# A change to a kernel

A Trainium2 kernel in raw Bass. Each change is traced through the code before it is run; then its result is given, and at the end why.

## The inputs

From the reference program:

~~~python
kernel_name = 'mk_lm_tower_d1_tok_ids1024_r4_4e2a29'
~~~

The reference program's inputs, by name, type and shape:

~~~text
x: int32 [4, 512]
L0_tok_weight: float32 [256, 50257]
L0_tok_bias: float32 [256]
L0_attn_x_r: float32 [1, 1, 256]
L0_attn_x_w: float32 [1, 1, 256]
L0_attn_x_k: float32 [1, 1, 256]
L0_attn_x_v: float32 [1, 1, 256]
L0_attn_x_a: float32 [1, 1, 256]
L0_attn_x_g: float32 [1, 1, 256]
L0_attn_w0: float32 [1, 1, 256]
L0_attn_w1: float32 [256, 64]
L0_attn_w2: float32 [64, 256]
L0_attn_a0: float32 [1, 1, 256]
L0_attn_a1: float32 [256, 64]
L0_attn_a2: float32 [64, 256]
L0_attn_v0: float32 [1, 1, 256]
L0_attn_v1: float32 [256, 32]
L0_attn_v2: float32 [32, 256]
L0_attn_g1: float32 [256, 128]
L0_attn_g2: float32 [128, 256]
L0_attn_k_k: float32 [1, 1, 256]
L0_attn_k_a: float32 [1, 1, 256]
L0_attn_r_k: float32 [4, 64]
L0_attn_Wr: float32 [256, 256]
L0_attn_Wk: float32 [256, 256]
L0_attn_Wv: float32 [256, 256]
L0_attn_Wo: float32 [256, 256]
L0_attn_ln_w: float32 [256]
L0_attn_ln_b: float32 [256]
L0_ffn_w_red: float32 [256, 16]
L0_ffn_wg: float32 [8, 16]
L0_ffn_W1: float32 [8, 256, 512]
L0_ffn_b1: float32 [8, 512]
L0_ffn_W2: float32 [8, 512, 256]
L0_ffn_b2: float32 [8, 256]
~~~

## The kernel

This version passes the check below. Parts that the changes do not touch are left out, as marked.

~~~python
import functools
from contextlib import ExitStack
import concourse.bass as bass
from concourse import mybir
F32 = mybir.dt.float32
U32 = mybir.dt.uint32
ALU = mybir.AluOpType
ACT = mybir.ActivationFunctionType
AX = mybir.AxisListType
B, T, C = 4, 512, 256
H, HS = 4, 64
L = 32
TILES = T // L
CH = 2
SLABS = TILES // CH
BLK = CH * B
NT = BLK * L
UN = CH * H
GR = 2 * H
SL = CH * L
E, HID, G = 8, 512, 16
HC = HID // 128
FT = 4
FN = FT * 128
WB, XB = 4, 8
ROUTE = """scan start place place2 rank rank_int slot_int slot blk ej esum_0 score_0 tot_b place_b more place2_b tiles rank_b end rank_int_b base slot_int_b both slot_b both2 blk_b sel_1 ej_b sel_2 passed owner owner2 esum score spare""".split()
SORTED = TILES + E - 1
DECAY = -0.6065306597126334
LIFT, LN2 = 20, 0.6931471805599453
LN_EPS, GN_EPS, KEY_LEAST = 1e-5, 0.00064, 1e-24
ORDER = """E.norm:3 E.turn:3 E.fold:3 E.mean:3
Q.X0:0 F.xn:2 P.norm:1 O.red:-1 Q.T0:0 P.v:1 Q.X1:0 P.lv:1 Q.T1:0 P.lwa:1 F.xT:2 O.yn:-1 N.st:-2 R.M:-2
Q.X2:0 P.vga:1 F.xx:2 Q.T2:0 P.key:1 P.wup:1 Q.W0:0 O.zT:-1 P.lg:1 E.out:1 N.rs:-2 Q.X3:0 P.cum:1 P.vc:1 N.lm:-2 P.decay:1 N.xn:-2
Q.T3:0 P.rt:1 Q.A0:0 P.kP:1 P.ar:1 P.tokk:1 P.bP:1 Q.S0:0 P.k:2 P.M:1 F.stats:3 F.rstd:3 P.q:1 O.out:-1
Q.W1:0 P.g:1 O.add:-1 Q.A1:0 P.tokb:1 P.masks:1 Q.S1:0 O.sq:0 P.r:2 """.split()
LAST = """Q.X0:7 U.1a:7 O.red:6 Q.T0:7 O.yn:6 U.1b:7 Q.X1:7 N.st:5 U.1c:7 N.rs:5 N.lm:5 Q.T1:7 Q.W0:7 Q.X2:7 O.zT:6 N.xn:5 R.M:5 Q.T2:7 O.half:6 Q.X3:7 O.out:6 Q.T3:7
R.M:6 O.add:6 U.1e:7 Q.A0:7 R.P:7 R.A:7 Q.S0:7 U.1h:7 N.st:6 N.rs:6 R.G0:7 N.lm:6 Q.W1:7 R.G1:7 U.1k:7 R.E:7 Q.A1:7 U.1m:7 R.G2:7 R.F:7 Q.S1:7 O.sq:7 R.S0:7 O.red:7 R.G3:7 R.S1:7 N.xn:6
R.S2:7 R.H0:7 R.H1:7 O.yn:7 O.zT:7 R.H2:7 R.H3:7 O.out:7 R.S3:7 R.M:7 O.add:7 N.st:7 N.rs:7""".split()
GROUPS = [(0, 4), (4, 8), (8, 12), (12, 14), (14, 16)]
EARLIER = 14
CHOICES = {1: (0, 0, 4), 3: (1, 4, 8), 5: (2, 8, 12), 6: (3, 12, 14), 7: (4, 14, 16)}
MIXES = ["x_k", "x_r", "x_v", "x_w", "x_a", "x_g"]
HEADED = ["k_k", "k_a", "a0"]
CONSTS = [("ident", 128), ("ones_bd", 128), ("tri", B * SL), ("within", 2 * L), ("pairs", L), ("eye", L), ("low", 4 * L), ("iota", E),
          ("before", 128), ("tile_rows", TILES), ("tile_no", SORTED), ("slots", 128), ("row_no", TILES), ("spare_no", SORTED), ("mixes", 2 * len(MIXES)), ("headed", 2 * len(HEADED)), ("r_k_of", H),
          ("ln_rows", 2 * C), ("expert_of", E), ("tile_less", SORTED)]
def routed(step):
    return ROUTE.index(step) + 1
def turns():
    steps = [(step[:step.index(":")], int(step[step.index(":") + 1:])) for step in ORDER]
    least, most = min(ahead for _, ahead in steps), max(ahead for _, ahead in steps)
    for turn in range(-most, SLABS - 1):
        for step, ahead in steps:
            if 0 <= turn + ahead < SLABS:
                yield step, turn + ahead
    for step in LAST:
        yield step[:step.index(":")], int(step[step.index(":") + 1:])
def build(nc, table, tokens, tok_bias, consts, W, w1, w2, a1, a2, v1, v2, g1, g2, w_red, wg, W1, W2, b2, kept, out):
    ctx = ExitStack()
    with ctx:
        def sem(name):
            return ctx.enter_context(nc.semaphore(name))
        at = [0]
        WORDS = 52000
        arena = ctx.enter_context(nc.sbuf_tensor("arena", [128, WORDS], F32))
        def carve(*dims):
            n = 1
            for d in dims:
                n *= d
            flat = arena[:, at[0]:at[0] + n]
            at[0] += n
            assert at[0] <= WORDS, at[0]
            if len(dims) == 1:
                return flat
            names = "abcdef"[:len(dims)]
            return flat.rearrange(f"p ({' '.join(names)}) -> p {' '.join(names)}",
                                  **{k: d for k, d in zip(names[:-1], dims[:-1])})
        res = xn2 = carve(TILES, C)
        cst = {}
# ... lines 80 to 85 left out
        less_k_a, less_mean, vmean, less_least, lifted_least = carve(2), carve(CH), carve(UN), carve(1), carve(1)
        ln_w, ln_b = cst["ln_rows"][:, 0:C], cst["ln_rows"][:, C:2 * C]
        stats = carve(CH, 6)
        stats2 = carve(TILES, 6)
        moments, moments2 = carve(CH, 2), carve(TILES, 2)
        stdev, rstd = carve(CH), carve(CH)
        stdev2, rstd2, less_mean2 = carve(TILES), carve(TILES), carve(TILES)
        eps_ln, eps_gn, lift = carve(1), carve(1), carve(1)
        ids = carve(TILES).bitcast(U32)
        zero_row = carve(C)
        ident = cst["ident"]
        wo_sb = carve(2, C + E)
        shared = at[0]
# ... lines 99 to 101 left out
        w2_sb, a2_sb, v2_sb, g2_sb = carve(C), carve(C), carve(C), carve(C)
        xn = carve(CH, C)
        xT = carve(2, CH + 1, B * L)
        xx = carve(2, NT).rearrange("p a (b t) -> p a b t", b=BLK)
        mix = [carve(2, NT) for _ in range(3)]
        low_v, low_w, low_a, low_g = carve(NT), carve(NT), carve(NT), carve(NT)
        r, k, kk, ksq, iclr, inv, t1, bn, rk = (carve(GR * SL) for _ in range(9))
        invp, kP, bP = (carve(GR * SL) for _ in range(3))
        prod = [carve(2, B, SL + 1) for _ in range(2)]
        ar = [carve(2, CH, B, 2 * L) for _ in range(2)]
        state = carve(B, 2, HS)
        v, v2nd, vgate, sig_w, gate, rtv = (carve(CH, C) for _ in range(6))
        vsum, rt = carve(UN), carve(UN)
        vc, gw, qg = ([carve(CH, C) for _ in range(2)] for _ in range(3))
        n_b, m_k = ([carve(UN, 2 * L) for _ in range(2)] for _ in range(2))
        k_tok, b_tok = ([carve(UN, HS) for _ in range(2)] for _ in range(2))
        tu = [carve(2, UN, L) for _ in range(2)]
        y_t = carve(UN, L)
        w_s, sa = carve(C), carve(C)
        ysq, yn, z = carve(CH, C), carve(CH, C), carve(CH, C)
        yvar, yrs = carve(UN), carve(UN)
        zT = carve(2, NT)
        attn_end = at[0]
        woT = carve(2, 2, 128)
# ... lines 126 to 154 left out
        ps = ctx.enter_context(nc.psum_tensor("ps", [128, 8, 512], F32))
        names = """wg_sum wg_inv fold_ps fold_ok route_ps top_ok route consts_in bias_in wk_in wr_in weights_in ids_in rows_in0 rows_in1 rows_in zeroed m_half w_half s_half biased res_ok stats1_ok
        mom1_ok sd1_ok rstd1_ok lessm_ok xn_ok xT_ps xT_carry xT_ok xx_ok mix_ok k_ps kk_ok sq_ok r_ps v_ps v_ok lv_ps lv_ok
        vd_ok lwa_ps la_ok vga_ps a_ok t1_ok vg_ok vs_ok v2_ok wup_ps sig_ok lg_ps g_ps g_ok cum_ps invp_ok nrm_ps nmax_ok
        lnk_ok key_ok rk_ok ar_ok rt_ps rt_ok kP_ok bP_ok tokk_ps tokk_ok tokb_ps tokb_ok vsum_ok vmean_ok vc_ok rtv_ok
        rtvb_ok m_ps nb_ok t0_ok u_ok x_ps x_ok t_ps t_ok w_ps w_ok sa_ps sa_ok s_ps y_ps s_ok0 s_sum s_ok1 ysq_ok yvar_ok
# ... lines 161 to 167 left out
        def after(engine, name, n, most=None):
            if n > 0:
                engine.wait_ge(s[name], n if most is None else min(n, most))
        def quarter(b):
            return slice(L * b, L * b + L)
        def half(e):
            return slice(HS * e, HS * e + HS)
        def by_group(x):
            return x.rearrange("p (g c t) -> p g c t", g=GR, c=CH)
        def pair(x, h2):
            return x[:, h2 * NT:(h2 + 1) * NT]
        def chunk(x, h2, c):
            return x[:, h2 * NT + c * 128:h2 * NT + (c + 1) * 128]
        def flat(x):
            return x.rearrange("p a b -> p (a b)")
        def per_unit(x):
            return x.rearrange("p c (h i) -> p (c h) i", h=H)
        @block.sync
        def _(sp):
# ... lines 187 to 200 left out
            def keep(i):
                of = kept[1 + i * CH * 128:1 + (i + 1) * CH * 128, :].rearrange("(c p) (w x) -> p c w x", p=128, w=2)
                sp.wait_ge(s["slab_ok"], i + 1)
                sp.dma_start(of[:, :, 1, :], res[:, i * CH:(i + 1) * CH, :]).then_inc(s["res_kept"], 16)
                sp.wait_ge(s["xn2_ok"], i + 1)
                sp.dma_start(of[:, :, 0, :], xn_last if i == SLABS - 1 else xn2[:, i * CH:(i + 1) * CH, :]).then_inc(s["xn2_kept"], 16)
            sp.wait_ge(s["rows_in1"], 16 * CH)
            for e in range(E):
# ... lines 209 to 212 left out
            def load_w(q):
                if q >= WB:
                    sp.wait_ge(s["pre_ok"], q - WB + 1)
                elif q >= 2:
                    sp.wait_ge(s[f"xs_in{q - 2}"], 16)
                e = sp.value_load(owner[0:1, q:q + 1], min_val=0, max_val=E - 1)
                sp.dma_start(W1_s[q % WB], W1[bass.ds(e, 1)].rearrange("e p x -> (e p) x")).then_inc(s[f"w1_in{q % WB}"], 16)
# ... lines 220 to 225 left out
        def _(pool):
            P = nc.gpsimd
            pool.dma_start(ids, tokens[:, :]).then_inc(s["ids_in"], 16)
            pool.wait_ge(s["ids_in"], 16)
            for t in range(TILES):
                pool.indirect_dma_start(out=res[:, t, :], out_offset=None, in_=table[:, :],
                                        in_offset=bass.IndirectOffsetOnAxis(ap=ids[:, t:t + 1], axis=0)
                                        ).then_inc(s[f"rows_in{t // CH}" if t < 2 * CH else "rows_in"], 16)
            pool.wait_ge(s["consts_in"], 16)
            pool.wait_ge(s["bias_in"], 16)
            def emit(step, i):
# ... lines 237 to 252 left out
                elif step == "P.vc":
                    pool.wait_ge(s["vmean_ok"], n)
                    P.tensor_tensor(per_unit(vc[par]), per_unit(v2nd), vmean.unsqueeze(2).broadcast_to([128, UN, HS]), ALU.subtract).then_inc(s["vc_ok"], 1)
                elif step == "P.q":
                    pool.wait_ge(s["rt_ok"], n)
                    P.tensor_tensor(per_unit(rtv), per_unit(v2nd), rt.unsqueeze(2).broadcast_to([128, UN, HS]), ALU.mult).then_inc(s["rtv_ok"], 1)
                    pool.wait_ge(s["rtv_ok"], n)
                    P.tensor_tensor(rtv, rtv, ln_b.unsqueeze(1).broadcast_to([128, CH, C]), ALU.add).then_inc(s["rtvb_ok"], 1)
                    pool.wait_ge(s["rtvb_ok"], n)
                    pool.wait_ge(s["g_ok"], n)
                    last = P.tensor_tensor(qg[par], rtv, gate, ALU.mult)
                    if i == SLABS - 1:
                        last.then_inc(s["qg_ok"], 1)
                elif step == "O.yn" and i < SLABS - 1:
                    pool.wait_ge(s["yn_ok"], n)
                    P.tensor_tensor(yn, yn, gw[par], ALU.mult).then_inc(s["yg_ok"], 1)
                    pool.wait_ge(s["yg_ok"], n)
                    P.tensor_tensor(z, yn, qg[par], ALU.add).then_inc(s["z_ok"], 1)
                elif step[:3] == "R.G":
                    g = int(step[3:])
# ... lines 273 to 283 left out
            def fetch(q):
                pool.indirect_dma_start(out=x_s[q % XB].rearrange("p w x -> p (w x)"), out_offset=None, in_=kept[:, :],
                                        in_offset=bass.IndirectOffsetOnAxis(ap=rows_u[:, q:q + 1], axis=0)
                                        ).then_inc(s[f"xs_in{q % XB}"], 16)
# ... lines 288 to 300 left out
        def _(act):
            A = nc.scalar
# ... lines 303 to 305 left out
            def emit(step, i):
                n, par = i + 1, i % 2
                if step == "F.rstd":
# ... lines 309 to 311 left out
                    A.activation(std1[:, i * CH:(i + 1) * CH], stdev[:, 0:CH], ACT.Exp, scale=0.5)
                    A.activation(rstd[:, 0:CH], stdev[:, 0:CH], ACT.Exp, scale=-0.5).then_inc(s["rstd1_ok"], 1)
                elif step == "F.xn":
                    act.wait_ge(s["lessm_ok"], n)
# ... lines 316 to 318 left out
                elif step == "F.xT":
                    after(act, "mix_ok", 6 * i)
                    A.copy(xT[:, :, 0, :], xT[:, :, CH, :]).then_inc(s["xT_carry"], 1)
                    act.wait_ge(s["xT_carry"], n)
                    act.wait_ge(s["xT_ps"], n)
                    A.copy(xT[:, :, 1:CH + 1, :], ps[:, 0, :].rearrange("p (a c t) -> p a c t", a=2, c=CH)).then_inc(s["xT_ok"], 1)
                elif step == "P.k":
                    act.wait_ge(s["k_ps"], n)
# ... lines 327 to 365 left out
                elif step == "P.g":
                    act.wait_ge(s["g_ps"], n)
                    A.copy(flat(gate), ps[:, 0, :]).then_inc(s["g_ok"], 1)
                elif step == "P.decay":
                    act.wait_ge(s["cum_ps"], n)
# ... lines 371 to 382 left out
                elif step == "P.rt":
                    act.wait_ge(s["rt_ps"], n)
                    after(act, "rtv_ok", i)
                    for c in range(CH):
                        A.activation(from_x[:, i * CH + c, :], ps[:, 1, 16 + c * E:16 + (c + 1) * E], ACT.Identity, scale=std1[:, i * CH + c:i * CH + c + 1])
                    A.copy(rt, ps[:, 1, 0:UN]).then_inc(s["rt_ok"], 1)
                elif step == "P.tokk":
                    act.wait_ge(s["tokk_ps"], n)
# ... lines 391 to 448 left out
                elif step == "O.zT":
                    act.wait_ge(s["zT_ps"], n)
                    A.copy(flat(zT), ps[:, 0 if i >= SLABS - 2 else 7, :]).then_inc(s["zT_ok"], 1)
            for step, i in turns():
                emit(step, i)
# ... lines 454 to 461 left out
            def copy_x(q):
                b = q % 2
                act.wait_ge(s["xsT_ps"], q + 1)
                if q >= 2:
                    act.wait_ge(s["h_ps"], q - 1)
                nc.scalar.copy(x_sT[b], ps[:, b, 0:256].rearrange("p (a t) -> p a t", a=2)).then_inc(s["xsT_ok"], 1)
            def gelu_h(q):
                act.wait_ge(s["pre_ok"], q + 1)
                nc.scalar.activation(hT[q % 2], h_pre[q % 2], ACT.Gelu).then_inc(s["act_ok"], 1)
# ... lines 471 to 479 left out
        def _(dve):
            V = nc.vector
# ... lines 482 to 504 left out
            def wanted_by(g):
                first, past = GROUPS[g]
                V.scalar_tensor_tensor(out=wanted[:, first:past], in0=cst["slots"].unsqueeze(1).broadcast_to([128, past - first, 128]), scalar=128.0,
                                       in1=place_of[:, first:past].unsqueeze(2).broadcast_to([128, past - first, 128]), op0=ALU.mult, op1=ALU.is_equal)
            def slots_by(g):
                first, past = GROUPS[g]
                return V.tensor_tensor(at_slot[:, first:past], cst["slots"].unsqueeze(1).broadcast_to([128, past - first, 128]),
                                       slot_f[:, first:past].unsqueeze(2).broadcast_to([128, past - first, 128]), ALU.is_equal)
            def mixed(j):
                for p in range(2):
                    last = V.scalar_tensor_tensor(out=mix[j % 3][:, p, :], in0=xx[:, p].rearrange("p b t -> p (b t)"),
                                                  scalar=mixed_by[MIXES[j]][:, p:p + 1],
                                                  in1=xT[:, p, 1:CH + 1, :].rearrange("p c t -> p (c t)"),
                                                  op0=ALU.mult, op1=ALU.add)
                return last
            def emit(step, i):
                n, par = i + 1, i % 2
                t_m, u_m = tu[par][:, 0], tu[par][:, 1]
                if step == "F.stats":
                    dve.wait_ge(*((s["rows_in"], 16 * (TILES - 2 * CH)) if i > 1 else (s[f"rows_in{i}"], 16 * CH)))
                    V.tensor_tensor(xn, res[:, i * CH:(i + 1) * CH, :], bias_rows.unsqueeze(1).broadcast_to([128, CH, C]), ALU.add).then_inc(s["biased"], 1)
                    dve.wait_ge(s["biased"], n)
                    for c in range(CH):
# ... lines 528 to 533 left out
                elif step == "F.xn":
                    dve.wait_ge(s["rstd1_ok"], n)
                    V.scalar_tensor_tensor(out=less_mean, in0=moments[:, 0:CH, 0], scalar=-1.0, in1=rstd[:, 0:CH], op0=ALU.mult, op1=ALU.mult).then_inc(s["lessm_ok"], 1)
                elif step == "F.xx":
                    dve.wait_ge(s["xT_ok"], n)
                    xb = xT.rearrange("p a c (b t) -> p a (c b) t", t=L)
                    V.tensor_tensor(xx[:, :, :, 1:L], xb[:, :, B:B + BLK, 0:L - 1], xb[:, :, B:B + BLK, 1:L], ALU.subtract)
                    V.tensor_tensor(xx[:, :, :, 0:1], xb[:, :, 0:BLK, L - 1:L], xb[:, :, B:B + BLK, 0:1], ALU.subtract).then_inc(s["xx_ok"], 1)
                    dve.wait_ge(s["xx_ok"], n)
                    mixed(0).then_inc(s["mix_ok"], 1)
# ... lines 544 to 570 left out
                elif step == "P.kP":
                    dve.wait_ge(s["invp_ok"], n)
                    V.tensor_tensor(kP, k, invp, ALU.mult).then_inc(s["kP_ok"], 1)
                elif step == "P.bP":
                    V.tensor_tensor(bP, bn, invp, ALU.mult).then_inc(s["bP_ok"], 1)
                elif step == "P.vc":
                    dve.wait_ge(s["v2_ok"], n)
# ... lines 578 to 638 left out
                elif step == "O.yn":
# ... lines 640 to 642 left out
                    if i == SLABS - 1:
                        dve.wait_ge(s["yn_ok"], n)
                        dve.wait_ge(s["qg_ok"], 1)
                        V.tensor_tensor(yn, yn, gw[par], ALU.mult).then_inc(s["yg_ok"], 1)
                        dve.wait_ge(s["yg_ok"], n)
                        V.tensor_tensor(z, yn, qg[par], ALU.add).then_inc(s["z_ok"], 1)
                elif step == "O.out":
                    rows = slice(i * CH, (i + 1) * CH)
# ... lines 651 to 695 left out
                elif step == "R.A":
                    dve.wait_ge(s["route_ps"], 1)
                    dve.wait_ge(s["ffn_set"], 2)
                    dve.wait_ge(s["res_ok"], SLABS)
                    dve.wait_ge(s["g_ok"], SLABS)
                    dve.wait_ge(s["tokb_ok"], SLABS)
                    rows = slice(0, EARLIER)
# ... lines 703 to 736 left out
                elif step[:3] == "R.G":
                    g = int(step[3:])
                    dve.wait_ge(s["route"], routed("ej"))
                    wanted_by(g)
                    slots_by(g).then_inc(s["mask_ok"], 1)
                elif step == "E.norm" and i == 0:
                    dve.wait_ge(s["ffn_in"], 32)
                    V.tensor_tensor(wgsq[0:E, :], wg_sb[0:E, :], wg_sb[0:E, :], ALU.mult).then_inc(s["wg_sum"], 1)
# ... lines 745 to 747 left out
                    V.tensor_scalar(wgs[0:E, 1:2], wgs[0:E, 0:1], 1e-8, None, ALU.max).then_inc(s["wg_sum"], 1)
                elif step == "E.turn" and i == 0:
                    dve.wait_ge(s["wg_inv"], 2)
                    V.tensor_scalar(wgn[0:E, :], wg_sb[0:E, :], wgs[0:E, 2:3], None, ALU.mult).then_inc(s["wgn_ok"], 1)
                elif step == "E.mean" and i == 0:
                    dve.wait_ge(s["fold_ps"], 3)
                    V.scalar_tensor_tensor(out=wl, in0=ps[:, 5, 0:E].unsqueeze(1).broadcast_to([128, 2, E]), scalar=-1.0 / C, in1=wl,
# ... lines 755 to 757 left out
            def done(step):
                dve.wait_ge(s["route"], routed(step))
# ... lines 760 to 763 left out
            V.tensor_tensor(place_e[:, late], ps[:, 3, 0:CH * E].rearrange("p (t e) -> p t e", e=E), last_count.unsqueeze(1).broadcast_to([128, CH, E]),
                            ALU.add).then_inc(s["route"], 1)
            emit("N.lm", SLABS - 1)
            done("tot_b")
            V.tensor_tensor(more, cst["tile_rows"].unsqueeze(1).broadcast_to([128, E, TILES]), total_e.unsqueeze(2).broadcast_to([128, E, TILES]),
# ... lines 769 to 812 left out
            V.tensor_scalar(owner_f, owner_f, float(E - 1), None, ALU.min).then_inc(s["route"], 1)
            done("owner2")
            V.tensor_copy(owner, owner_f).then_inc(s["owner_u"], 1)
            dve.wait_ge(s["exp_ok"], 2)
            V.reduce_sum(esum[:, late], ex[:, late], axis=AX.X).then_inc(s["route"], 1)
            done("esum")
            V.reciprocal(score[:, late], esum[:, late]).then_inc(s["route"], 1)
            done("score")
            V.tensor_tensor(score_at[:, late], at_slot[:, late], score[:, late].unsqueeze(2).broadcast_to([128, CH, 128]), ALU.mult).then_inc(s["sel_ok"], 1)
            dve.wait_ge(s["route_ps"], 4)
            V.tensor_copy(rows_u, ps[:, 5, 0:SORTED]).then_inc(s["lists_ok"], 1)
            V.scalar_tensor_tensor(out=spare_f, in0=ps[:, 5, 0:SORTED], scalar=0.0, in1=cst["spare_no"], op0=ALU.is_equal, op1=ALU.mult).then_inc(s["route"], 1)
            done("spare")
            V.tensor_tensor(out_u, ps[:, 5, 0:SORTED], spare_f, ALU.add).then_inc(s["lists_ok"], 1)
            dve.wait_ge(s["route_ps"], 6)
            V.tensor_copy(row_score, ps[:, 4, 0:SORTED]).then_inc(s["lists_ok"], 1)
            def pre(q):
                b = q % 2
                dve.wait_ge(s["h_ps"], q + 1)
                V.tensor_tensor(h_pre[b], ps[:, 2 + b, :].rearrange("p (m t) -> p m t", m=HC),
                                W1_s[q % WB][:, 2 * HID:2 * HID + HC].unsqueeze(2).broadcast_to([128, HC, 128]), ALU.add).then_inc(s["pre_ok"], 1)
            def result(q):
                b = q % 2
                e = dve.value_load(owner[0:1, q:q + 1], min_val=0, max_val=E - 1)
                dve.wait_ge(s["o2_ps"], q + 1)
                V.tensor_tensor(o_b[b], ps[:, 6 + b, 0:C], b2_sb[:, bass.ds(e * C, C)], ALU.add).then_inc(s["ob_ok"], 1)
                dve.wait_ge(s["ob_ok"], q + 1)
                if q >= 2:
                    dve.wait_ge(s[f"o_out{b}"], 16 * (q // 2))
                V.scalar_tensor_tensor(out=o_s[b], in0=o_b[b], scalar=row_score[:, q:q + 1], in1=x_s[q % XB][:, 1, :], op0=ALU.mult,
                                       op1=ALU.add).then_inc(s["o2_ok"], 1)
            dve.wait_ge(s["b2_in"], 16)
            dve.wait_ge(s["lists_ok"], 3)
            pre(0)
            for q in range(SORTED):
                if q + 1 < SORTED:
                    pre(q + 1)
                result(q)
        @block.tensor
        def _(pe):
            pe.wait_ge(s["consts_in"], 16)
            pe.wait_ge(s["zeroed"], 1)
            mul = functools.partial(nc.tensor.matmul, skip_group_check=True)
            tri_1 = cst["tri"].rearrange("p (b x) -> p b x", b=B)[:, :, 0:L]
            r_k_of = cst["r_k_of"]
            def unit(n):
                pe.wait_ge(s["g_ok"], SLABS)
                for _ in range(n):
                    mul(ps[:, 0, 0:C], ident, ln_w, start=True, stop=True)
            def output(at, c):
                for kt in range(2):
                    last = mul(ps[:, at + c, 0:C + E], zT[:, kt, c * 128:(c + 1) * 128], wo_sb[:, kt, :], start=kt == 0, stop=kt == 1)
                return last
            def places(g, bank, at, made):
                for t in range(*GROUPS[g]):
                    last = mul(ps[:, bank, at:at + 128], wanted[:, t], made[:, t], start=t == 0, stop=t == TILES - 1)
                return last
            def headed(w, src, bank):
                for h2 in range(2):
                    for kt in range(2):
                        last = mul(pair(ps[:, bank, :], h2), w[:, kt, h2 * 128:(h2 + 1) * 128], src[:, kt, :], start=kt == 0, stop=kt == 1)
                return last
            def by_token(w, src, bank):
                for c in range(CH):
                    for kt in range(2):
                        last = mul(ps[:, bank, c * C:(c + 1) * C], src[:, kt, c * 128:(c + 1) * 128], w[:, kt, :], start=kt == 0, stop=kt == 1)
                return last
            def up_by_token(w, src, bank, rows):
                for c in range(CH):
                    last = mul(ps[:, bank, c * C:(c + 1) * C], src[0:rows, c * 128:(c + 1) * 128], w[0:rows, :], start=True, stop=True)
                return last
            def to_tokens(src, bank):
                for c in range(CH):
                    for h2 in range(2):
                        last = nc.tensor.transpose(ps[:, bank, c * C + h2 * 128:c * C + (h2 + 1) * 128], chunk(src, h2, c), ident)
                return last
            def emit(step, i):
                n, par = i + 1, i % 2
                t_m, u_m = tu[par][:, 0], tu[par][:, 1]
                if step == "F.xT":
                    pe.wait_ge(s["xn_ok"], n)
                    after(pe, "lv_ok", i)
                    for p in range(2):
                        for c in range(CH):
                            last = nc.tensor.transpose(ps[:, 0, p * NT + c * 128:p * NT + (c + 1) * 128], xn[:, c, p * 128:(p + 1) * 128], ident)
                    last.then_inc(s["xT_ps"], 1)
                elif step == "P.k":
                    if i == 0:
                        pe.wait_ge(s["wk_in"], 16)
                    pe.wait_ge(s["mix_ok"], 6 * i + 1)
                    after(pe, "rt_ok", i)
                    headed(w_sb["k"], mix[0], 1).then_inc(s["k_ps"], 1)
                elif step == "P.r":
                    if i == 0:
# ... lines 907 to 910 left out
                elif step == "P.v":
# ... lines 912 to 914 left out
                    by_token(w_sb["v"], mix[2], 3).then_inc(s["v_ps"], 1)
                elif step == "P.lv":
                    if i == 0:
                        pe.wait_ge(s["fold_ok"], 3)
                    after(pe, "g_ok", i)
                    for kt in range(2):
                        mul(ps[0:32, 0, 0:NT], v1_sb[:, kt, :], mix[2][:, kt, :], start=kt == 0, stop=kt == 1)
                        last = mul(ps[32:32 + E, 0, 0:NT], wl[:, kt, :], xT[:, kt, 1:CH + 1, :].rearrange("p c t -> p (c t)"), start=kt == 0, stop=kt == 1)
                    last.then_inc(s["lv_ps"], 1)
                elif step == "P.lwa":
                    pe.wait_ge(s["mix_ok"], 6 * i + 5)
                    pe.wait_ge(s["nmax_ok"], n)
# ... lines 927 to 929 left out
                    last.then_inc(s["lwa_ps"], 1)
                elif step == "P.vga":
                    pe.wait_ge(s["la_ok"], n)
                    for c in range(CH):
                        mul(ps[:, 2, c * C:(c + 1) * C], low_v[0:33, c * 128:(c + 1) * 128], v2_sb[0:33, :], start=True, stop=True)
                        last = mul(pair(ps[:, 1, :], c), a2_sb[64:128, c * 128:(c + 1) * 128], low_a[64:128, :], start=True, stop=True)
                    last.then_inc(s["vga_ps"], 1)
                elif step == "P.wup":
                    up_by_token(w2_sb, low_w, 3, 65).then_inc(s["wup_ps"], 1)
                elif step == "P.lg":
                    after(pe, "xT_ok", i + 2, 1 * SLABS)
                    for kt in range(2):
                        last = mul(ps[:, 0, 0:NT], g1_sb[:, kt, :], mix[2][:, kt, :], start=kt == 0, stop=kt == 1)
                    last.then_inc(s["lg_ps"], 1)
                elif step == "P.g":
                    pe.wait_ge(s["tokk_ok"], n)
                    up_by_token(g2_sb, low_g, 0, 128).then_inc(s["g_ps"], 1)
                elif step == "P.cum":
                    pe.wait_ge(s["sig_ok"], n)
                    for h2 in range(2):
                        mul(pair(ps[:, 2, :], h2), sig_w[:, 0, h2 * 128:(h2 + 1) * 128], cst["tri"], start=True, stop=False)
                        last = mul(pair(ps[:, 2, :], h2)[:, 128:256], sig_w[:, 1, h2 * 128:(h2 + 1) * 128], cst["tri"][:, 0:128], start=False, stop=True)
                    last.then_inc(s["cum_ps"], 1)
                elif step == "P.norm":
                    pe.wait_ge(s["sq_ok"], n)
                    after(pe, "tokb_ok", i)
                    mul(ps[:, 1, :], cst["ones_bd"], ksq, start=True, stop=True).then_inc(s["nrm_ps"], 1)
                elif step == "P.rt":
                    pe.wait_ge(s["rk_ok"], n)
                    for c in range(CH):
                        nc.tensor.transpose(ps[:, 1, 16 + c * E:16 + (c + 1) * E], low_x[32:32 + E, c * 128:(c + 1) * 128], ident[32:32 + E, 32:32 + E])
                    for c in range(CH):
                        for h2 in range(2):
                            last = mul(ps[:, 1, c * H + 2 * h2:c * H + 2 * h2 + 2], chunk(rk, h2, c), r_k_of[:, 2 * h2:2 * h2 + 2], start=True, stop=True)
                    last.then_inc(s["rt_ps"], 1)
                elif step == "P.tokk":
                    pe.wait_ge(s["kP_ok"], n)
                    to_tokens(kP, 0).then_inc(s["tokk_ps"], 1)
                elif step == "P.tokb":
                    after(pe, "kk_ok", i + 2, 1 * SLABS)
                    to_tokens(bP, 1).then_inc(s["tokb_ps"], 1)
                elif step == "P.M":
                    pe.wait_ge(s["bP_ok"], n)
                    for hp in range(2):
                        for part, (src, bank) in enumerate(((bP, 2), (kP, 3))):
                            if hp:
                                pe.wait_ge(s["m_half"], 2 * i + part + 1)
                            for c in range(CH):
                                for h in (hp, hp + 2):
                                    for b in range(B):
                                        u = c * H + h
                                        last = mul(ps[quarter(b), bank, u * 2 * L:(u + 1) * 2 * L], chunk(src, h // 2, c)[half(hp), quarter(b)],
                                                   ar[par][half(hp), h // 2, c, b, :], start=True, stop=True)
                            if not hp:
                                last.then_inc(s["m_half"], 1)
                    last.then_inc(s["m_ps"], 1)
                elif step == "Q.X0":
                    pe.wait_ge(s["u_ok"], 4 * i + 1)
                    if i == 0:
# ... lines 989 to 993 left out
                    last.then_inc(s["x_ps"], 1)
                elif step == "Q.T0":
                    pe.wait_ge(s["x_ok"], 4 * i + 1)
                    for u in range(UN):
# ... lines 998 to 1085 left out
                elif step == "Q.S0":
# ... lines 1087 to 1099 left out
                    for h in range(H):
                        for b in (2, 3):
                            q = quarter(b)
                            last = mul(ps[half(h % 2), 6 + b % 2, b // 2 * 128 + h // 2 * HS:b // 2 * 128 + (h // 2 + 1) * HS], k_tok[par][q, 0 * H + h, :],
                                       vc[par][q, 0, half(h)], start=False, stop=False)
                    for h in range(H):
                        for b in (2, 3):
# ... lines 1107 to 1116 left out
                elif step == "Q.W1":
                    for part, bank, at in ((0, 4, 0), (L, 5, 1 * C)):
                        for h in range(H):
                            for b in range(B):
                                q, u = quarter(b), 1 * H + h
                                mul(ps[q, bank, at + h * HS:at + (h + 1) * HS], m_k[par][q, u, part:part + L], vc[par][q, 1, half(h)],
                                    start=h == 0 and (part == 0 or 1 == 0), stop=False)
                    pe.wait_ge(s["s_ok0"], n)
                    for h in (0, 2):
                        for b in range(B):
                            last = mul(ps[quarter(b), 4, half(h)], ar[par][half(0), h // 2, 1, b, 0:L], state[half(0), b, h // 2, :], start=False, stop=True)
                    last.then_inc(s["w_half"], 1)
                    for h in (0, 2):
                        for b in range(B):
                            last = mul(ps[quarter(b), 5, 1 * C + h * HS:1 * C + (h + 1) * HS], ar[par][half(0), h // 2, 1, b, L:2 * L], state[half(0), b, h // 2, :], start=False, stop=False)
                    last.then_inc(s["w_half"], 1)
                    pe.wait_ge(s["w_half"], 4 * i + 3)
                    for h in (1, 3):
                        for b in range(B):
                            last = mul(ps[quarter(b), 4, half(h)], ar[par][half(1), h // 2, 1, b, 0:L], state[half(1), b, h // 2, :], start=False, stop=True)
                    last.then_inc(s["w_ps"], 1)
                    pe.wait_ge(s["w_half"], 4 * i + 4)
                    for h in (1, 3):
                        for b in range(B):
                            last = mul(ps[quarter(b), 5, 1 * C + h * HS:1 * C + (h + 1) * HS], ar[par][half(1), h // 2, 1, b, L:2 * L], state[half(1), b, h // 2, :], start=False, stop=False)
                    last
                elif step == "Q.A1":
# ... lines 1144 to 1149 left out
                    if i < SLABS - 1:
                        after(pe, "slab_ok", i)
                        for h in range(H):
                            for b in (0, 1):
                                q = quarter(b)
                                last = mul(ps[half(h % 2), 6 + b % 2, b // 2 * 128 + h // 2 * HS:b // 2 * 128 + (h // 2 + 1) * HS], k_tok[par][q, 1 * H + h, :],
                                           vc[par][q, 1, half(h)], start=h < 2, stop=False)
                elif step == "Q.S1":
                    pe.wait_ge(s["sa_ok"], 2 * i + 2)
# ... lines 1159 to 1170 left out
                    if i < SLABS - 1:
                        pe.wait_ge(s["s_half"], 2 * i + 2)
                        for h in range(H):
                            for b in (2, 3):
                                q = quarter(b)
                                last = mul(ps[half(h % 2), 6 + b % 2, b // 2 * 128 + h // 2 * HS:b // 2 * 128 + (h // 2 + 1) * HS], k_tok[par][q, 1 * H + h, :],
                                           vc[par][q, 1, half(h)], start=False, stop=False)
                        for h in range(H):
                            for b in (2, 3):
                                q = quarter(b)
                                last = mul(ps[half(h % 2), 6 + b % 2, b // 2 * 128 + h // 2 * HS:b // 2 * 128 + (h // 2 + 1) * HS], b_tok[par][q, 1 * H + h, :],
                                           sa[q, half(h)], start=False, stop=True)
                        last.then_inc(s["s_ps"], 1)
                    for h in range(H // 2, H):
                        for b in range(B):
                            q = quarter(b)
                            last = mul(ps[q, 5, 1 * C + h * HS:1 * C + (h + 1) * HS], n_b[par][q, 1 * H + h, L:2 * L], sa[q, half(h)],
                                       start=False, stop=True)
                    last.then_inc(s["y_ps"], 1)
                elif step == "O.zT":
                    pe.wait_ge(s["z_ok"], n)
                    if i == SLABS - 2:
                        pe.wait_ge(s["g_ok"], SLABS)
                    for p in range(2):
                        for c in range(CH):
                            last = nc.tensor.transpose(ps[:, 0 if i >= SLABS - 2 else 7, p * NT + c * 128:p * NT + (c + 1) * 128], z[:, c, p * 128:(p + 1) * 128], ident)
                    last.then_inc(s["zT_ps"], 1)
                elif step == "E.turn" and i == 0:
                    pe.wait_ge(s["wgn_ok"], 1)
                    nc.tensor.transpose(ps[0:G, 4, 0:E], wgn[0:E, :], ident[0:E, 0:E]).then_inc(s["fold_ps"], 1)
                elif step == "E.fold" and i == 0:
                    pe.wait_ge(s["fold_ok"], 1)
                    for p in range(2):
                        last = mul(ps[:, 4, (2 + p) * E:(3 + p) * E], wred_sb[0:G, p * 128:(p + 1) * 128], wgT[0:G, :], start=True, stop=True)
                    last.then_inc(s["fold_ps"], 1)
                elif step == "E.mean" and i == 0:
                    pe.wait_ge(s["fold_ok"], 2)
                    pe.wait_ge(s["ffn_set"], 1)
                    for p in range(2):
                        last = mul(ps[:, 5, 0:E], ones_sb, wl[:, p, :], start=p == 0, stop=p == 1)
                    last.then_inc(s["fold_ps"], 1)
                elif step == "E.out" and i == 0:
                    pe.wait_ge(s["fold_ok"], 3)
                    pe.wait_ge(s["weights_in"], 16 * 10)
                    for p in range(2):
                        for kt in range(2):
                            last = nc.tensor.transpose(ps[:, 4, (p * 2 + kt) * 128:(p * 2 + kt + 1) * 128], wo_sb[:, kt, p * 128:(p + 1) * 128], ident)
                    last.then_inc(s["fold_ps"], 1)
                    pe.wait_ge(s["fold_ok"], 4)
                    for kt in range(2):
                        for p in range(2):
                            last = mul(ps[:, 6, kt * E:(kt + 1) * E], woT[:, p, kt, :], wl[:, p, :], start=p == 0, stop=p == 1)
                    last.then_inc(s["fold_ps"], 1)
                elif step[:2] == "U.":
                    unit(int(step[2]))
                elif step == "R.P":
                    pe.wait_ge(s["onehot_ok"], 4)
                    pe.wait_ge(s["tokb_ok"], SLABS)
                    first = onehot[:, 0:EARLIER]
                    mul(ps[:, 1, 0:EARLIER * E], cst["before"], first.rearrange("p t e -> p (t e)"), start=True, stop=True)
                    mul(ps[:, 1, EARLIER * E:2 * EARLIER * E], ones_sb, first.rearrange("p t e -> p e t"), start=True, stop=True).then_inc(s["route_ps"], 1)
                elif step[:3] == "R.S":
                    g = int(step[3:])
                    pe.wait_ge(s["mask_ok"], g + 1)
                    pe.wait_ge(s["row_ok"], g + 1)
                    places(g, 1, C, row_at)
                elif step == "O.half":
                    pe.wait_ge(s["zT_ok"], n)
                    after(pe, "logits_ok", i)
                    output(2, 0)
                elif step == "O.out":
                    pe.wait_ge(s["zT_ok"], n)
                    after(pe, "logits_ok", i)
                    if i < SLABS - 2:
                        pe.wait_ge(s["s_ok0"], i + 2)
                        output(6, 0)
                        last = output(6, 1)
                    elif i == SLABS - 2:
                        last = output(2, 1)
                    else:
                        pe.wait_ge(s["s_ok0"], SLABS)
                        for c in range(CH):
                            for kt in range(2):
                                last = mul(ps[:, 4, c * E:(c + 1) * E], zT[:, kt, c * 128:(c + 1) * 128], wo_sb[:, kt, C:C + E], start=kt == 0, stop=kt == 1)
                        last.then_inc(s["lz_ps"], 1)
                        output(6, 0)
                        last = output(6, 1)
                    last.then_inc(s["o_ps"], 1)
            for step, i in turns():
                emit(step, i)
            mm = nc.tensor.matmul
            pe.wait_ge(s["onehot_ok"], 5)
            one, two = onehot[:, EARLIER], onehot[:, EARLIER + 1]
            mul(ps[:, 3, 0:CH * E], cst["before"], onehot[:, EARLIER:].rearrange("p t e -> p (t e)"), start=True, stop=False)
            mul(ps[:, 3, E:3 * E], ones_sb, one.unsqueeze(1).broadcast_to([128, 2, E]), start=False, stop=False)
            mul(ps[:, 3, 2 * E:3 * E], ones_sb, two, start=False, stop=True).then_inc(s["route_ps"], 1)
            pe.wait_ge(s["slab_ok"], SLABS - 1)
            for g in range(4):
                pe.wait_ge(s["score_ok"], g + 1)
                places(g, 2, 0, score_at)
            pe.wait_ge(s["mask_ok"], 6)
            places(4, 1, C, row_at).then_inc(s["route_ps"], 1)
            pe.wait_ge(s["lt_ok"], 1)
            pe.wait_ge(s["sel_ok"], 1)
            mm(ps[:, 5, 0:SORTED], by_place[:, 0], chosen, start=True, stop=True).then_inc(s["route_ps"], 1)
            pe.wait_ge(s["sel_ok"], 2)
            places(4, 2, 0, score_at).then_inc(s["route_ps"], 1)
            pe.wait_ge(s["lt_ok"], 2)
            mm(ps[:, 4, 0:SORTED], by_place[:, 1], chosen, start=True, stop=True).then_inc(s["route_ps"], 1)
            unit(6)
            pe.wait_ge(s["w2_in"], 16 * E)
            def up_x(q):
                b = q % 2
                pe.wait_ge(s[f"xs_in{q % XB}"], 16 * (q // XB + 1))
                if q >= 2:
                    pe.wait_ge(s["xsT_ok"], q - 1)
                for p in range(2):
                    last = nc.tensor.transpose(ps[:, b, p * 128:(p + 1) * 128], x_s[q % XB][:, 0, p * 128:(p + 1) * 128], ident)
                last.then_inc(s["xsT_ps"], 1)
            def up_h(q):
                b = q % 2
                pe.wait_ge(s[f"w1_in{q % WB}"], 16 * (q // WB + 1))
                pe.wait_ge(s["xsT_ok"], q + 1)
                if q >= 2:
                    pe.wait_ge(s["pre_ok"], q - 1)
                for m in range(HC):
                    for p in range(2):
                        last = mm(ps[:, 2 + b, m * 128:(m + 1) * 128], W1_s[q % WB][:, p * HID + m * 128:p * HID + (m + 1) * 128], x_sT[b][:, p, :],
                                  start=p == 0, stop=p == 1)
                last.then_inc(s["h_ps"], 1)
            def down_h(q, e):
                b = q % 2
                pe.wait_ge(s["act_ok"], q + 1)
                if q >= 2:
                    pe.wait_ge(s["ob_ok"], q - 1)
                for m in range(HC):
                    last = mm(ps[:, 6 + b, 0:C], hT[b][:, m, :], W2_sb[:, bass.ds(e * (HC * C) + m * C, C)], start=m == 0, stop=m == HC - 1)
                last.then_inc(s["o2_ps"], 1)
            pe.wait_ge(s["owner_u"], 1)
            up_x(0)
            up_h(0)
            up_x(1)
            for q in range(SORTED):
                e = pe.value_load(owner[0:1, q:q + 1], min_val=0, max_val=E - 1)
                if q + 1 < SORTED:
                    up_h(q + 1)
                if q + 2 < SORTED:
                    up_x(q + 2)
                down_h(q, e)
def kernel(**inputs):
    import numpy as np
    import concourse.bacc as bacc
    from concourse.bass_utils import run_bass_kernel_spmd
    a = {name: np.asarray(value) for name, value in inputs.items()}
    P = "L0_attn_"
    def two(w):
        return np.ascontiguousarray(w.reshape(2, 128, -1).transpose(1, 0, 2))
# ... lines 1328 to 1337 left out
    made = {
        "ident": np.eye(128, dtype=f), "ones_bd": bd64,
        "tri": ((row[:, None] // L == pos[None, :] % 128 // L) & (t[:, None] <= pos[None, :] % L + L * (pos[None, :] // 128))).astype(f),
        "within": np.concatenate([strict, (t[:, None] <= col[None, :]).astype(f)], axis=1),
# ... lines 1342 to 1355 left out
        "tile_less": (np.arange(SORTED)[None, :] - row[:, None] % TILES).astype(f),
        "ln_rows": np.broadcast_to(np.concatenate([a[P + "ln_w"], a[P + "ln_b"]]), (128, 2 * C)),
    }
    arrays = {
# ... lines 1360 to 1375 left out
    args = [nc.dram_tensor(name, value.shape, mybir.dt.from_np(value.dtype), kind="ExternalInput").ap()
            for name, value in arrays.items()]
    args.append(nc.dram_tensor("kept", (TILES * 128 + 1, 2 * C), F32, kind="Internal").ap())
    args.append(nc.dram_tensor("out", ((TILES + SORTED) * 128 + 1, C), F32, kind="ExternalOutput").ap())
# ... lines 1380 to 1383 left out
~~~

## The check

Each version is built for the chip and then run in the instruction-level simulator with its race detector on. The run must end, and the outputs must be finite and agree with the reference within bounds. A version can fail by a data race, a semaphore race, a deadlock, NaN or inf, wrong values, a read of memory that it has not written, or a refusal by the build. The simulator fills memory that was never written with NaN and refuses most reads of bytes that still belong to an earlier tile. The race detector takes semaphore waits and drains, with what follows from them, as order. Queue order serves between TensorE's matmuls and transposes, except in the row-tile case below; on another engine it does not order a compute instruction's write after an earlier compute instruction's read, whatever the distance. It also counts as data races, when nothing orders them, two engines on one PSUM bank and 32-partition quadrant, reads included; two matmuls from different row tiles of one tiling mode into one bank and quadrant; and two Pool instructions in which different Q7 cores both read or both write the same 16 partitions, the cores being counted from each operand's start partition. A wait on an engine's compute instruction covers its earlier compute instructions. Most reads of SBUF or PSUM bytes last written under another tensor's name are refused, padding included.

## Change 1, to the kernel above

~~~diff
--- before.py
+++ after.py
@@ -29,9 +29,9 @@
 LIFT, LN2 = 20, 0.6931471805599453
 LN_EPS, GN_EPS, KEY_LEAST = 1e-5, 0.00064, 1e-24
 ORDER = """E.norm:3 E.turn:3 E.fold:3 E.mean:3
-Q.X0:0 F.xn:2 P.norm:1 O.red:-1 Q.T0:0 P.v:1 Q.X1:0 P.lv:1 Q.T1:0 P.lwa:1 F.xT:2 O.yn:-1 N.st:-2 R.M:-2
-Q.X2:0 P.vga:1 F.xx:2 Q.T2:0 P.key:1 P.wup:1 Q.W0:0 O.zT:-1 P.lg:1 E.out:1 N.rs:-2 Q.X3:0 P.cum:1 P.vc:1 N.lm:-2 P.decay:1 N.xn:-2
-Q.T3:0 P.rt:1 Q.A0:0 P.kP:1 P.ar:1 P.tokk:1 P.bP:1 Q.S0:0 P.k:2 P.M:1 F.stats:3 F.rstd:3 P.q:1 O.out:-1
+Q.X0:0 F.xn:2 P.norm:1 O.red:-1 Q.T0:0 P.v:1 Q.X1:0 P.lv:1 U.1A:1 Q.T1:0 P.lwa:1 U.2B:1 F.xT:2 U.1C:1 O.yn:-1 N.st:-2 R.M:-2
+Q.X2:0 P.vga:1 U.2D:1 F.xx:2 Q.T2:0 P.key:1 P.wup:1 U.2E:1 Q.W0:0 O.zT:-1 P.lg:1 U.1F:1 E.out:1 N.rs:-2 Q.X3:0 P.cum:1 U.2G:1 P.vc:1 N.lm:-2 P.decay:1 N.xn:-2
+Q.T3:0 P.rt:1 U.1H:1 Q.A0:0 P.kP:1 P.ar:1 P.tokk:1 U.1I:1 P.bP:1 Q.S0:0 P.k:2 P.M:1 F.stats:3 F.rstd:3 P.q:1 O.out:-1
 Q.W1:0 P.g:1 O.add:-1 Q.A1:0 P.tokb:1 P.masks:1 Q.S1:0 O.sq:0 P.r:2 """.split()
 LAST = """Q.X0:7 U.1a:7 O.red:6 Q.T0:7 O.yn:6 U.1b:7 Q.X1:7 N.st:5 U.1c:7 N.rs:5 N.lm:5 Q.T1:7 Q.W0:7 Q.X2:7 O.zT:6 N.xn:5 R.M:5 Q.T2:7 O.half:6 Q.X3:7 O.out:6 Q.T3:7
 R.M:6 O.add:6 U.1e:7 Q.A0:7 R.P:7 R.A:7 Q.S0:7 U.1h:7 N.st:6 N.rs:6 R.G0:7 N.lm:6 Q.W1:7 R.G1:7 U.1k:7 R.E:7 Q.A1:7 U.1m:7 R.G2:7 R.F:7 Q.S1:7 O.sq:7 R.S0:7 O.red:7 R.G3:7 R.S1:7 N.xn:6
@@ -855,10 +855,11 @@
             mul = functools.partial(nc.tensor.matmul, skip_group_check=True)
             tri_1 = cst["tri"].rearrange("p (b x) -> p b x", b=B)[:, :, 0:L]
             r_k_of = cst["r_k_of"]
-            def unit(n):
-                pe.wait_ge(s["g_ok"], SLABS)
+            def unit(n, bank):
+                if bank == 0:
+                    pe.wait_ge(s["g_ok"], SLABS)
                 for _ in range(n):
-                    mul(ps[:, 0, 0:C], ident, ln_w, start=True, stop=True)
+                    mul(ps[:, bank, 0:C], ident, ln_w, start=True, stop=True)
             def output(at, c):
                 for kt in range(2):
                     last = mul(ps[:, at + c, 0:C + E], zT[:, kt, c * 128:(c + 1) * 128], wo_sb[:, kt, :], start=kt == 0, stop=kt == 1)
@@ -1221,8 +1222,8 @@
                         for p in range(2):
                             last = mul(ps[:, 6, kt * E:(kt + 1) * E], woT[:, p, kt, :], wl[:, p, :], start=p == 0, stop=p == 1)
                     last.then_inc(s["fold_ps"], 1)
-                elif step[:2] == "U.":
-                    unit(int(step[2]))
+                elif step[:2] == "U." and i in (0, SLABS - 1):
+                    unit(int(step[2]), 0 if i else 7)
                 elif step == "R.P":
                     pe.wait_ge(s["onehot_ok"], 4)
                     pe.wait_ge(s["tokb_ok"], SLABS)
@@ -1277,7 +1278,7 @@
             places(4, 2, 0, score_at).then_inc(s["route_ps"], 1)
             pe.wait_ge(s["lt_ok"], 2)
             mm(ps[:, 4, 0:SORTED], by_place[:, 1], chosen, start=True, stop=True).then_inc(s["route_ps"], 1)
-            unit(6)
+            unit(6, 0)
             pe.wait_ge(s["w2_in"], 16 * E)
             def up_x(q):
                 b = q % 2
~~~

### Trace

1. The diff, hunk by hunk.
 - ORDER gains nine entries: U.1A, U.2B, U.1C, U.2D, U.2E, U.1F, U.2G, U.1H, U.1I, all with ahead 1. LAST is untouched.
 - `unit(n)` becomes `unit(n, bank)`. The wait on `g_ok` for SLABS is kept only for bank 0. The matmul writes `ps[:, bank, 0:C]`, which is columns 0:256 of that bank on all 128 partitions.
 - The dispatch becomes `step[:2] == "U." and i in (0, SLABS - 1)` with `unit(int(step[2]), 0 if i else 7)`. It touches bank 7 for i = 0 and bank 0 for i = 7.
 - The closing `unit(6)` becomes `unit(6, 0)`, with the same bank and wait as before.

2. Constants and the turn loop. T = 512, L = 32, TILES = 16, CH = 2, SLABS = 8. In `turns()`, `most` is 3 (E.norm:3, F.stats:3), so `for turn in range(-most, SLABS - 1)` runs turn = -3 to 6. An entry with ahead 1 is yielded when `0 <= turn + ahead < SLABS`. That gives i = 0 at turn -1, i = 1 at turn 0, i = 4 at turn 3, and i = 7 at turn 6. For i = 1 to 6 the new branch condition is false. The steps left in the chain compare against other names ("R.P", "R.S", "O.half", "O.out"), so nothing is emitted. Two slabs do emit: 0 and 7.

3. Name parsing. `step[:step.index(":")]` turns "U.1A:1" into "U.1A", and `int(step[2])` is 1. "U.2B" gives 2. The capital suffixes match no printed test in the other engines' chains, such as `step[:3] == "R.G"`. Parsing is in order.

4. First emitting slab, i = 0, turn -1. `0 if i else 7` gives bank 7, so no `g_ok` wait is issued. The operands are `ident` and `ln_w`, both F32 in SBUF under constants that TensorE covers with `pe.wait_ge(s["consts_in"], 16)`. The output is 128 partitions by 256 fp32, which is 1 KiB, within one 2 KiB bank. The moving width of 256 is legal. Nothing reads the result.

5. Does anyone else touch bank 7 around turn -1? The printed E steps use banks 4, 5 and 6: `ps[0:G, 4, 0:E]`, `ps[:, 5, 0:E]`, `ps[:, 6, kt * E:...]`. The slab 0 P steps use banks 0 to 3. `O.zT` uses bank 7 first for i = 0, at turn 1. The state matmuls write `6 + b % 2` in Q.A and Q.S, which begin at turn 0, and the printed Q.A1 ones carry `start=h < 2`. These are later in program order on TensorE, and matmuls complete in program order. Row tiles differ, since the units use the full array and the state matmuls use quarter rows. That is a different tiling mode, and many steps with waits lie between. Part of Q.A0 is left out, so its start flags cannot be read. On the printed lines no bank 7 conflict appears.

6. Second emitting slab, i = 7, turn 6. Now `0 if i else 7` evaluates to 0, because 7 is truthy. So U.1A at turn 6 calls `unit(1, 0)`, which first issues `pe.wait_ge(s["g_ok"], SLABS)`, a wait for 8. In the version before, every U entry lay in LAST, after turn 6 had been yielded completely. The question is whether `g_ok` can be 8 at this new place.

7. Who increments `g_ok`? ScalarE does, in P.g: `act.wait_ge(s["g_ps"], n)` and then `A.copy(flat(gate), ps[:, 0, :]).then_inc(s["g_ok"], 1)`. That is one increment per slab, so slab i brings it to i + 1. This agrees with `after(pe, "g_ok", i)` in P.lv and with R.A on VectorE waiting for SLABS. The eighth increment needs n = 8, hence `g_ps >= 8`.

8. Who raises `g_ps` to 8? TensorE does, in P.g with i = 7: `up_by_token(g2_sb, low_g, 0, 128).then_inc(s["g_ps"], 1)`. P.g stands in ORDER as "P.g:1" on the last line, after Q.W1. LAST holds no P.g entry. So P.g for slab 7 exists once, at turn 6.

9. Positions on TensorE at turn 6: Q.X0(6), P.norm(7), Q.T0(6), P.v(7), Q.X1(6), P.lv(7), then U.1A(7), Q.T1(6), ..., Q.W1(6), P.g(7). By hand, P.g has run for slabs 0 to 6 by the end of turn 5, so `g_ps` is 7 and `g_ok` reaches 7. P.lv(7) waits for `g_ok >= 7` and passes. U.1A(7) then waits for 8. P.g(7), the only producer of the eighth `g_ps`, lies behind this wait on the same instruction stream.

10. Could the stream pass the wait? The queue page of the Trainium skill on TensorE allows only LDWEIGHTS to be pulled ahead; MATMULs keep program order. The wait is in TensorE's own program, and P.g(7) has its waits and matmuls after it. ScalarE sits at P.g(7), or earlier on another TensorE product such as `lwa_ps`, and cannot increment. Neither side can move.

11. Could an unseen line give an extra `g_ok` increment? Parts of the ScalarE emit are left out. An extra increment would break the one-per-slab protection of bank 0 that P.lv relies on through `after(pe, "g_ok", i)`. The printed P.g is the slab's producer, and its wait on `g_ps` with n fixes the pairing. The cycle stands on printed lines.

12. Remaining places. The U entries of LAST all carry i = 7, so they call bank 0 with the old wait, as before. They come after turn 6 and would be satisfied if reached. `unit(6, 0)` equals the old call. The entries U.2B to U.1I at i = 7 repeat the same impossible wait before P.g(7). Had they run, U.2B and U.1C could also have written bank 0 between P.lv's result and its evacuation, but the first wait is never passed, so that is not met.

13. Weighing. The bank 7 units of slab 0 look harmless. The condition admits i = 7 from ORDER as well as from LAST, so at turn 6 TensorE waits for `g_ok >= 8` ahead of the P.g that leads to it. This holds on every schedule and comes before any doubt over bank 0 contents. The forecast is a run that stops with all engines waiting.

Verdict before the run: it deadlocks (chance of passing: 3 in 100).

### Result

The version deadlocked.

~~~text
DeadlockException: Deadlock detected!
simulate(): machine quiescent with 66 timeline(s) still parked — deadlock:
  core 0 I-1496: parked on SemWait { wait: SyncWait { sync_type: semaphore, id: 142, ant_name: Some("lwa_ps"), wait_mode: sem_ge_imm, wait_value: Some(8), wait_reg: None }, receive_overhead_ns: 8 }
  core 0 I-2455: parked on SemWait { wait: SyncWait { sync_type: semaphore, id: 182, ant_name: Some("t_ps"), wait_mode: sem_ge_imm, wait_value: Some(26), wait_reg: None }, receive_overhead_ns: 7 }
[cut]
~~~

## Trying a fix

Step 9 found this fault. At `U.1A` with i = 7 TensorE waits for `g_ok` 8; `lwa_ps` 8 needs P.lwa(7), and `t_ps` 26 = 4 * 6 + 2 needs Q.T1(6), both later in that stream. Other parked entries are cut. Only LAST's lowercase entries may run at 7.

~~~diff
--- before.py
+++ after.py
@@ -1223,5 +1223,5 @@
                             last = mul(ps[:, 6, kt * E:(kt + 1) * E], woT[:, p, kt, :], wl[:, p, :], start=p == 0, stop=p == 1)
                     last.then_inc(s["fold_ps"], 1)
-                elif step[:2] == "U." and i in (0, SLABS - 1):
+                elif step[:2] == "U." and (i == 0 or (i == SLABS - 1 and step[3:].islower())):
                     unit(int(step[2]), 0 if i else 7)
                 elif step == "R.P":
~~~

The nine uppercase entries now emit only for slab 0, into bank 7 without a `g_ok` wait; the lowercase entries of LAST keep bank 0 after P.g(7). No wait is lost and the cycle is gone. The remaining risk is a left-out access to bank 7 before turn 0, or a left-out state matmul lacking its start flag. Printed lines show neither, so a pass is likely. Chance of passing: 90 in 100.

The patched version passed the check.

The patched version passed, which confirms that the uppercase `U.` entries at i = 7 caused the deadlock; it was not run on a chip. The patch cures the fault with no added order. It gives up only the nine slab 7 entries that could not run there; the slab 0 units stay in bank 7. That Q.T1(6) raises `t_ps` to 26 is likely, since its increment is left out.

## Why change 1 failed

The deciding rule comes from the code: one engine's program holds the wait before the instruction that feeds it, so no schedule of the other engines can satisfy it. Before the change the same wait was safe because every `U.` entry stood in LAST, after P.g(7). A chip would hang too; the Trainium skill's TensorE page lets only LDWEIGHTS be pulled ahead. Not run on a chip.

The trace in hindsight. The forecast was right. Steps 6 to 9 decided it, and they hold. Step 11 closed a doubt about left-out ScalarE lines by inference, and the message agrees with it. Step 5 left bank 7 open because Q.A0 is partly unseen; the patched version keeps the slab 0 units in bank 7, so the simulator's check accepts them. Step 12 named a possible second fault, bank 0 overwritten between P.lv and its evacuation. It was never reached, and its evacuation lines are left out. It does not fit U.1F to U.1I: P.lg(7) has by then written bank 0 itself, so those four would land on the results of P.lg or P.tokk, not of P.lv. The patched version does not have it, since the uppercase entries emit for slab 0 only, into bank 7.

To carry over. When an entry with a lookahead is added to a step schedule and shares a branch with tail entries, expand it for the last slab, and check that each wait it then issues is fed by something earlier in that engine's own program, or by another engine that does not itself depend on something later in it.
